# A change to a kernel

A Trainium2 kernel in raw Bass. Each change is traced through the code before it is run; then its result is given, and at the end why.

## The inputs

From the reference program:

~~~python
kernel_name = 'mk_decoder_preln_d1_seqx_r4_f136d1'
~~~

The reference program's inputs, by name, type and shape:

~~~text
x: float32 [4, 512, 256]
ctx_1024: float32 [4, 512, 256]
L0_attn_W_in: float32 [768, 256]
L0_attn_conv_w: float32 [384, 1, 4]
L0_attn_conv_b: float32 [384]
L0_attn_W_g: float32 [768, 384]
L0_attn_b_g: float32 [768]
L0_attn_forget_base: float32 [384]
L0_attn_W_out: float32 [256, 384]
L0_xattn_wq: float32 [256, 256]
L0_xattn_bq: float32 [256]
L0_xattn_wk: float32 [256, 256]
L0_xattn_bk: float32 [256]
L0_xattn_wv: float32 [256, 256]
L0_xattn_bv: float32 [256]
L0_xattn_wo: float32 [256, 256]
L0_xattn_bo: float32 [256]
L0_xattn_pos_bias: float32 [512, 512]
L0_xattn_gamma: float32 [256]
L0_xattn_beta: float32 [256]
L0_xattn_w1: float32 [256, 1024]
L0_xattn_b1: float32 [1024]
L0_xattn_w2: float32 [1024, 256]
L0_xattn_b2: float32 [256]
L0_ffn_wqkv: float32 [2, 256, 1536]
L0_ffn_q_scale: float32 [2, 64]
L0_ffn_k_scale: float32 [2, 64]
L0_ffn_wo: float32 [2, 512, 256]
L0_ffn_ln_g: float32 [2, 256]
L0_ffn_ln_b: float32 [2, 256]
L0_ffn_w1: float32 [2, 256, 1364]
L0_ffn_b1: float32 [2, 1364]
L0_ffn_w2: float32 [2, 682, 256]
L0_ffn_b2: float32 [2, 256]
~~~

## The kernel

This version passes the check below. Parts that the changes do not touch are left out, as marked.

~~~python
from contextlib import ExitStack
import concourse.bass as bass
from concourse import mybir
F32 = mybir.dt.float32
F32R = mybir.dt.float32r
ALU = mybir.AluOpType
ACT = mybir.ActivationFunctionType
AX_X = mybir.AxisListType.X
P = 128
NB, T, D = 4, 512, 256
TT = T // P
NT = NB * TT
# ... lines 13 to 18 left out
LAYERS, HEADS, DH = 2, 8, 64
INNER = HEADS * DH
KI = INNER // P
# ... lines 22 to 42 left out
def build(nc, stages, x, ctx_in, cols_in, rows_in, w_in, w_gate, w_out, wq, wk, wv, wo_x, pos_bias,
          w1_x, w2_x, lcols_in, qk_scale, rope, wqkv, wo_l, wm_l, out):
    with ExitStack() as ctx:
        def sb(name, shape, dt=F32, stack=ctx):
            return stack.enter_context(nc.sbuf_tensor(name, shape, dt))
# ... lines 48 to 53 left out
        minus_half = sb("minus_half", [P, 2 * HEADS])
# ... lines 55 to 58 left out
        rstd = sb("rstd", [P, TT])
        normed = sb("normed", [P, TT, D])
        t_hi = sb("t_hi", [P, KD, T], F32R)
        t_lo = sb("t_lo", [P, KD, T], F32R)
        lcols = sb("lcols", [P, LAYERS, NLCOL])
        inner = sb("inner", [P, NT, D])
        w_stage = sb("w_stage", [P, KD * 3 * INNER])
        st_scan = ExitStack()
        scanned = sb("scanned", [P, KR, T], stack=st_scan)
        st_scan.close()
        wo_sb = sb("wo_sb", [P, KI, D])
        qk_scale_sb = sb("qk_scale_sb", [P, LAYERS, 2, DH])
        rope_sb = sb("rope_sb", [P, 4, TT, DH])
        st12 = ExitStack()
        w_qkv_hi = sb("w_qkv_hi", [P, 3, KD, D], F32R, stack=st12)
        w_qkv_lo = sb("w_qkv_lo", [P, 3, KD, D], F32R, stack=st12)
        w_o = sb("w_o", [P, KD, D], stack=st12)
        st_in = ExitStack()
        w_in_hi = sb("w_in_hi", [P, KD, 2 * RH], F32R, stack=st_in)
        w_in_lo = sb("w_in_lo", [P, KD, 2 * RH], F32R, stack=st_in)
        w_gate_hi = sb("w_gate_hi", [P, KR, 2 * RH], F32R, stack=st_in)
        w_gate_lo = sb("w_gate_lo", [P, KR, 2 * RH], F32R, stack=st_in)
        st_in.close()
        emb = sb("emb", [P, NT, D], stack=st12)
        ew_t = sb("ew_t", [P, TT, T], stack=st12)
        ek = sb("ek", [P, KD, T], stack=st12)
        ekv = sb("ekv", [P, KD, T], stack=st12)
        eq = sb("eq", [P, KD, T], stack=st12)
        ew_stat = sb("ew_stat", [P, TT, 2], stack=st12)
        minus_bq = sb("minus_bq", [P, KD], stack=st12)
        kstat = sb("kstat", [P, KD, 3], stack=st12)
        st_bias = ExitStack()
        ew = sb("ew", [P, TT, T], stack=st_bias)
        st_bias.close()
        w_1_lo = sb("w_1_lo", [P, KD, FH], F32R, stack=st12)
        w_1_hi = sb("w_1_hi", [P, KD, FH], F32R, stack=st12)
        w_2 = sb("w_2", [P, KF, D], stack=st12)
        rows = sb("rows", [P, 4, D], stack=st12)
        st1 = ExitStack()
        w_out_sb = sb("w_out_sb", [P, KR, D], stack=st1)
        raw = sb("raw", [P, KR, TAPS - 1 + T], stack=st1)
        conv = sb("conv", [P, KR, T], stack=st1)
        conv_hi = sb("conv_hi", [P, KR, T], F32R, stack=st1)
        conv_lo = sb("conv_lo", [P, KR, T], F32R, stack=st1)
        gate_act = sb("gate_act", [P, 2, KR, T], stack=st1)
        th_in = sb("th_in", [P, KR, T], stack=st1)
        alpha = sb("alpha", [P, KR, T], stack=st1)
        beta = sb("beta", [P, KR, T], stack=st1)
        fb_tmp = sb("fb_tmp", [P, 3, KR], stack=st1)
        m4sp = sb("m4sp", [P, KR], stack=st1)
        half_bf = sb("half_bf", [P, 2 * KR], stack=st1)
        quarter = sb("quarter", [P, 1], stack=st1)
        st1.close()
        st2 = ExitStack()
        ek_tok = sb("ek_tok", [P, TT, D], stack=st2)
        ekv_tok = sb("ekv_tok", [P, TT, D], stack=st2)
        y = sb("y", [P, KD, T], stack=st2)
        mix = sb("mix", [P, TT, D], stack=st2)
        a_tok = sb("a_tok", [P, TT, D], stack=st2)
# ... lines 118 to 125 stand in the diff
        lrstd = sb("lrstd", [P, 2, TT], stack=st2)
        st2.close()
        st12.close()
        wqkv_hi = sb("wqkv_hi", [P, KD, 3 * INNER], F32R)
        wqkv_lo = sb("wqkv_lo", [P, KD, 3 * INNER], F32R)
        x_hi = sb("x_hi", [P, KD * (T + 1)], F32R)
# ... lines 132 to 137 stand in the diff
        wm_lo = sb("wm_lo", [P, WM_COLS], F32R)
        q_tok = sb("q_tok", [P, 2, INNER])
        k_tok = sb("k_tok", [P, 2, INNER])
        norms = sb("norms", [P, 3, 2 * HEADS])
        q_rnorm = sb("q_rnorm", [P, 4, HEADS])
        row_max = sb("row_max", [P, 2, HEADS])
        row_bias = sb("row_bias", [P, 2, HEADS])
        row_sum = sb("row_sum", [P, 2, HEADS])
        row_rsum = sb("row_rsum", [P, HEADS])
        v_tok = sb("v_tok", [P, TT, INNER])
# ... lines 148 to 162 stand in the diff
        hidden_lo = sb("hidden_lo", [P, KH - 1, T], F32R)
        (x0_in, xr_in, col_in, w1s_in, wg_in, wor_in, aft_in, ctx_sem, pos_in, mlp_in, rows_sem) = signals(
            "x0_in xr_in col_in w1s_in wg_in wor_in aft_in ctx_sem pos_in mlp_in rows_sem")
        (pool_ready, fb_step, fb_vec, ready_consts) = signals("pool_ready fb_step fb_vec ready_consts")
        (n_stats, n_aggr, n_eps, n_rstd, n_norm) = signals("n_stats n_aggr n_eps n_rstd n_norm")
        (a_tp, a_tp_out, a_full, a_thf, a_th, a_gelu, a_exp, a_sq, a_beta, a_raw, a_tap0, a_tap, a_conv,
         a_xs0, a_xs, a_scan, a_gh, a_o, a_res) = signals(
            "a_tp a_tp_out a_full a_thf a_th a_gelu a_exp a_sq a_beta a_raw a_tap0 a_tap a_conv "
            "a_xs0 a_xs a_scan a_gh a_o a_res")
        (e_band, e_max, e_neg, e_exp, e_tp, e_tp_out) = signals("e_band e_max e_neg e_exp e_tp e_tp_out")
        (b_emb, b_embo, b_tp, b_tp_out, b_full, b_kmax, b_kbias, b_ek, b_ekv, b_eq, b_tk, b_tk_out, b_aft, b_den,
         b_rec, b_y, b_o, b_mix, b_ta, b_ta_out, b_relu, b_f1, b_ab2, b_f2, b_sum, b_res) = signals(
            "b_emb b_embo b_tp b_tp_out b_full b_kmax b_kbias b_ek b_ekv b_eq b_tk b_tk_out b_aft b_den b_rec "
            "b_y b_o b_mix b_ta b_ta_out b_relu b_f1 b_ab2 b_f2 b_sum b_res")
        (l_stats, l_aggr, l_eps, l_rstd, l_mid, a_out, l_out) = signals(
            "l_stats l_aggr l_eps l_rstd l_mid a_out l_out")
        (n_inner, b_x2, out_sum) = signals("n_inner b_x2 out_sum")
        (c_zero, c_tab, c_lcols, c_xs, c_xt, c_xt_out, c_p, c_sq, c_v, c_ss, c_clip, c_rn, c_rq, c_rope, c_add,
         c_kn, c_t, c_kt, c_qe, c_qo, c_qk, c_tt, c_nb, c_ex, c_pt, c_pt_out, c_pv, c_ri, c_on, c_ot, c_ot_out,
         c_wo, c_res) = signals(
            "c_zero c_tab c_lcols c_xs c_xt c_xt_out c_p c_sq c_v c_ss c_clip c_rn c_rq c_rope c_add c_kn c_t "
            "c_kt c_qe c_qo c_qk c_tt c_nb c_ex c_pt c_pt_out c_pv c_ri c_on c_ot c_ot_out c_wo c_res")
        (d_shift, d_stats, d_aggr, d_eps, d_rstd, d_norm, d_tp, d_tp_out, d_w1, d_gelu, d_act, d_w2, d_res0) = signals(
            "d_shift d_stats d_aggr d_eps d_rstd d_norm d_tp d_tp_out d_w1 d_gelu d_act d_w2 d_res0")
        (rope_in, wqkv_in, wo_in, wm_in, wq_hi, wq_lo, wm_copied, wm_split, c_xt_lo, d_full, d_in_hi, d_in_lo,
         d_hi) = signals(
            "rope_in wqkv_in wo_in wm_in wq_hi wq_lo wm_copied wm_split c_xt_lo d_full d_in_hi d_in_lo d_hi")
        (out_sem,) = signals("out_sem")
        (win_hi, win_lo, wg_hi, wg_split, wx_in, wx_hi, wx_lo, ctx_last, a_tp_lo, a_conv_hi, a_conv_lo, b_tp_lo,
# ... lines 192 to 198 stand in the diff
        ov = out.rearrange("b (t p) d -> p (b t) d", p=P)
        cv = ctx_in.rearrange("b (t p) d -> p (b t) d", p=P)
        def wait_alone(engine, sem, value):
            engine.wait_ge(sem, value)
            if not isinstance(value, int):
                engine.nop(nofuse=True)
        @block.sync
        def _(sp):
            sp.dma_start(stream[:, 0:TT, :], xv[:, 0:TT, :]).then_inc(x0_in, 16)
            sp.dma_start(cols[:, :], cols_in).then_inc(col_in, 16)
            sp.dma_start(w_raw[:, 0:WIN_COLS], w_in.rearrange("p k n -> p (k n)")).then_inc(w1s_in, 16)
            sp.dma_start(w_raw[:, WIN_COLS:WIN_COLS + WG_COLS], w_gate.rearrange("p k n -> p (k n)"))\
                .then_inc(wg_in, 16)
            sp.dma_start(stream[:, TT:NT, :], xv[:, TT:NT, :]).then_inc(xr_in, 16)
            sp.dma_start(w_out_sb[:, :, :], w_out).then_inc(wor_in, 16)
            sp.dma_start(ew[:, :, :], pos_bias).then_inc(pos_in, 16)
            sp.dma_start(rows[:, :, :], rows_in).then_inc(rows_sem, 16)
            sp.dma_start(w_o[:, :, :], wo_x).then_inc(aft_in, 16)
            sp.dma_start(w_2[:, :, :], w2_x).then_inc(mlp_in, 16)
            sp.dma_start(lcols[:, :, :], lcols_in).then_inc(rope_in, 16)
            sp.wait_ge(win_lo, 2 * KD)
            sp.wait_ge(wg_split, KR)
            for i, src in enumerate((wq, wk, wv)):
                sp.dma_start(w_raw[:, i * KD * D:(i + 1) * KD * D], src.rearrange("p k n -> p (k n)"))\
                    .then_inc(wx_in, 16)
            sp.dma_start(w_raw[:, 3 * KD * D:3 * KD * D + KD * FH], w1_x.rearrange("p k n -> p (k n)"))\
                .then_inc(wx_in, 16)
            sp.wait_ge(a_full, 12 * (NB - 1) + 2 * KR)
            sp.dma_start(emb[:, 0:NT - TT, :], cv[:, 0:NT - TT, :]).then_inc(ctx_sem, 16)
            sp.wait_ge(a_full, 12 * NB)
            sp.dma_start(emb[:, NT - TT:NT, :], cv[:, NT - TT:NT, :]).then_inc(ctx_last, 16)
            def load_att(l):
                sp.dma_start(w_stage[:, :], wqkv[l].rearrange("p k n -> p (k n)")).then_inc(wqkv_in, 16)
                if l:
                    sp.wait_ge(c_wo, l * NT)
                sp.dma_start(wo_sb[:, :, :], wo_l[l]).then_inc(wo_in, 16)
            def load_mlp(l, b):
                sp.dma_start(w_stage[:, 0:WM_QUARTER], wm_l[l, :, b * WM_QUARTER:(b + 1) * WM_QUARTER])\
                    .then_inc(wm_in, 16)
            def shift(l, b):
                m = l * NB + b
                sp.wait_ge(c_res, l * NT + b * TT + TT)
                sp.wait_ge(d_norm, 8 * m)
                sp.dma_start(shifted[1:P, :, :], inner[0:P - 1, b * TT:(b + 1) * TT, P:D]).then_inc(d_shift, 16)
                sp.dma_start(shifted[0:1, 1:TT, :], inner[P - 1:P, b * TT:(b + 1) * TT - 1, P:D]).then_inc(d_shift, 16)
            sp.wait_ge(a_o, 2 * NB)
            sp.dma_start(rope_sb[:, :, :, :], rope).then_inc(rope_in, 16)
            sp.dma_start(qk_scale_sb[:, :, :, :], qk_scale).then_inc(rope_in, 16)
            load_att(0)
            for l in range(LAYERS):
                sp.wait_ge(wq_lo, 2 * 3 * (l + 1))
                for b in range(NB):
                    if b:
                        sp.wait_ge(wm_split, WM_PIECES * (l * NB + b))
                    load_mlp(l, b)
                shift(l, 0)
                if l < LAYERS - 1:
                    sp.wait_ge(wm_split, WM_PIECES * NB * (l + 1))
                    load_att(l + 1)
# ... lines 258 to 264 left out
        def _(pool):
# ... lines 266 to 313 left out
            def rstd_affine(i, s):
                wait_alone(pool, l_aggr, 4 * i + 4)
                pool.tensor_scalar(lveps[:, s, :], lmv[:, s, :, 1], 1.0, LN_EPS, ALU.mult, ALU.add)\
                    .then_inc(l_eps, 1)
                pool.wait_ge(l_eps, i + 1)
                pool.tensor_tensor(lrstd[:, s, :], lveps[:, s, :], minus_half[:, 0:TT], ALU.pow).then_inc(l_rstd, 1)
# ... lines 320 to 325 left out
            def add_out(b):
                pool.wait_ge(l_out, TT * b + TT)
                pool.tensor_tensor(stream[:, tiles(b), :], stream[:, tiles(b), :], mixed_out[:, :, :], ALU.add)\
                    .then_inc(b_x2, 1)
# ... lines 330 to 349 left out
            rstd_affine(0, 0)
            add_b2(0)
            def finish(b, nxt, norm2):
# ... lines 353 to 355 left out
                rstd_affine(2 * b + 1, 1)
                if nxt:
                    rstd_affine(2 * b + 2, 0)
                add_out(b)
                if nxt:
                    add_b2(b + 1)
                rstd_of(2 * b + NB + 3 if norm2 else b + 2 * NB)
            with pool.Fori(0, NB - 2) as b:
                finish(b, True, True)
            finish(NB - 2, True, False)
            def copy_tile(n, tile, par, batch_done):
                pool.wait_ge(b_res, batch_done)
                if not (isinstance(n, int) and n < 2):
                    wait_alone(pool, c_xt, n - 1)
                pool.tensor_copy(x_tile[:, par, :], inner[:, tile, :]).then_inc(c_xs, 1)
            def rotate(n, par):
                for i, dst in enumerate((q_tok, k_tok)):
                    pool.wait_ge(c_rope, 6 * n + 3 * i + 3)
                    if not (isinstance(n, int) and n < 2):
                        pool.wait_ge(c_t, 2 * n - 2)
                    pool.tensor_tensor(dst[:, par, :], rot[:, 2 * i, :], rot[:, 2 * i + 1, :], ALU.add)\
                        .then_inc(c_add, 1)
            def rnorm(n, w):
                pool.wait_ge(c_ss, n + 1)
                if not (isinstance(n, int) and n == 0):
                    wait_alone(pool, c_kn, n)
                pool.tensor_scalar(norms[:, 1, :], norms[:, 0, :], 1e-24, 1.0, ALU.max, ALU.mult).then_inc(c_clip, 1)
                pool.wait_ge(c_clip, n + 1)
                pool.tensor_tensor(norms[:, 2, :], norms[:, 1, :], minus_half[:, :], ALU.pow).then_inc(c_rn, 1)
                wait_alone(pool, c_rn, n + 1)
                pool.tensor_scalar(q_rnorm[:, w, :], norms[:, 2, 0:HEADS], QK_SCALE, 0.0, ALU.mult, ALU.add)\
                    .then_inc(c_rq, 1)
            def split_mlp_weights(l, b, piece):
                m = l * NB + b
                src = w_stage[:, piece * WM_PIECE:(piece + 1) * WM_PIECE]
                dst = bass.ds(b * WM_QUARTER + piece * WM_PIECE, WM_PIECE)
                wait_alone(pool, wm_in, 16 * m + 16)
                pool.tensor_copy(wm_hi[:, dst], src).then_inc(wm_copied, 1)
                pool.wait_ge(wm_copied, WM_PIECES * m + piece + 1)
                pool.tensor_tensor(wm_lo[:, dst], src, wm_hi[:, dst].bitcast(F32), ALU.subtract)\
                    .then_inc(wm_split, 1)
            def attention(n0, b, l, nxt):
                for w in range(TT):
                    if w == 0 or nxt:
                        copy_tile(n0 + w + 3, (b + (w + 3) // TT) * TT + (w + 3) % TT, (w + 3) % 2,
                                  l * NB + b + (w + 3) // TT + 1)
                    if w < 2 or nxt:
                        rotate(n0 + w + 2, w % 2)
                        rnorm(n0 + w + 2, (w + 2) % TT)
                    if w:
                        split_mlp_weights(l, b, w - 1)
            def mlp_rstd(m):
                wait_alone(pool, d_aggr, 4 * m + 4)
                pool.tensor_scalar(var_eps[:, :], mean_var[:, :, 1], 1.0, LN_EPS, ALU.mult, ALU.add)\
                    .then_inc(d_eps, 1)
                pool.wait_ge(d_eps, m + 1)
                pool.tensor_tensor(rstd[:, :], var_eps[:, :], minus_half[:, 0:TT], ALU.pow).then_inc(d_rstd, 1)
            pool.wait_ge(b_ta, KD * NB)
            pool.memset(x_hi[:, T:T + 1].bitcast(F32), 0.0).then_inc(c_zero, 1)
# ... lines 415 to 435 stand in the diff
                with pool.Fori(0, NB - 1) as b:
                    attention(n0 + b * TT, b, l, True)
                attention(n0 + (NB - 1) * TT, NB - 1, l, False)
                mlp_rstd(l * NB)
                with pool.Fori(0, NB - 1) as b:
                    mlp_rstd(l * NB + b + 1)
                if l < LAYERS - 1:
                    for w in range(3):
                        copy_tile(n0 + NT + w, w, w % 2, (l + 1) * NB + 1)
                    for w in range(2):
                        rotate(n0 + NT + w, w)
                        rnorm(n0 + NT + w, w)
            for b in range(NB):
                pool.wait_ge(b_res, NB * LAYERS + b + 1)
                pool.tensor_tensor(stream[:, tiles(b), :], stream[:, tiles(b), :], inner[:, tiles(b), :], ALU.add)\
                    .then_inc(out_sum, 1)
        @block.vector
        def _(dve):
            def norm(n, b, to_inner=False):
                for t in range(TT):
                    dve.bn_stats(stats[:, t, 0:6], stream[:, b * TT + t, :]).then_inc(n_stats, 1)
                for t in range(TT):
                    wait_alone(dve, n_stats, 4 * n + t + 1)
                    dve.bn_aggr(mean_var[:, t, :], stats[:, t, 0:6]).then_inc(n_aggr, 1)
                dve.wait_ge(n_rstd, n + 1)
                for t in range(TT):
                    dst = inner[:, b * TT + t, :] if to_inner else normed[:, t, :]
                    done = n_norm if not to_inner else n_inner if t < TT - 1 else b_res
                    dve.tensor_scalar(dst, stream[:, b * TT + t, :], mean_var[:, t, 0:1],
                                      rstd[:, t:t + 1], ALU.subtract, ALU.mult).then_inc(done, 1)
            def conv_low(b, j):
                dve.wait_ge(a_conv_hi, 3 * b + j + 1)
                dve.tensor_tensor(conv_lo[:, j, :], conv[:, j, :], conv_hi[:, j, :].bitcast(F32), ALU.subtract)\
                    .then_inc(a_conv_lo, 1)
            def conv_taps(b):
                for j in range(KR):
                    dve.wait_ge(a_tap0, 3 * b + j + 1)
                    for k in range(1, TAPS):
                        ins = dve.scalar_tensor_tensor(
                            conv[:, j, :], raw[:, j, TAPS - 1 - k:TAPS - 1 - k + T],
                            cols[:, C_CONVW + TAPS * j + TAPS - 1 - k:C_CONVW + TAPS * j + TAPS - k],
                            conv[:, j, :], ALU.mult, ALU.add)
                        if k < TAPS - 1:
                            ins.then_inc(a_tap, 1)
                            dve.wait_ge(a_tap, 6 * b + 2 * j + k)
                        else:
                            ins.then_inc(a_conv, 1)
                    if j:
                        conv_low(b, j - 1)
                conv_low(b, KR - 1)
            def low_part(b, out, done):
                for c in range(KD):
                    dve.wait_ge(out, KD * b + c + 1)
                    dve.tensor_tensor(t_lo[:, c, :], bank[c][:, :], t_hi[:, c, :].bitcast(F32), ALU.subtract)\
                        .then_inc(done, 1)
            def gated_input(b, j):
                dve.wait_ge(a_th, 3 * b + j + 1)
                dve.scalar_tensor_tensor(th_in[:, j, :], th_in[:, j, :], 1.0, conv[:, j, :], ALU.add,
                                         ALU.mult).then_inc(a_xs0, 1)
# ... lines 495 to 588 left out
            def add_mlp(b, h):
                dve.wait_ge(b_f2, 2 * b + h + 1)
                dve.tensor_tensor(a_b2[:, 2 * h:2 * h + 2, :], a_b2[:, 2 * h:2 * h + 2, :],
                                  bank[6 + h][:, :].rearrange("p (t d) -> p t d", t=2), ALU.add)\
                    .then_inc(b_sum, 1)
            def mlp_sum(b):
                dve.wait_ge(b_ab2, b + 1)
                for h in range(2):
                    add_mlp(b, h)
# ... lines 598 to 666 left out
            def mixing(b, norm2):
# ... lines 668 to 677 left out
                dve.wait_ge(b_x2, b)
                norm_affine(2 * b + 1, 1, a_b2, mixed_out, 2 * b + 2, l_out)
                dve.wait_ge(b_x2, b + 1)
# ... lines 681 to 698 left out
            def rope_products(n, w, i):
# ... lines 700 to 703 left out
                cos = rope_l[:, 2 * i, w:w + 1, :].to_broadcast([P, HEADS, DH])
# ... lines 705 to 707 left out
                for lo, other in ((0, DH // 2), (DH // 2, 0)):
                    sin = rope_l[:, 2 * i + 1, w:w + 1, lo:lo + DH // 2].to_broadcast([P, HEADS, DH // 2])
# ... lines 710 to 716 left out
            def norm_keys(n, par):
# ... lines 718 to 720 left out
                dve.tensor_tensor(k, k, norms[:, 2, HEADS:2 * HEADS].unsqueeze(2).to_broadcast([P, HEADS, DH]),
                                  ALU.mult).then_inc(c_kn, 1)
            def q_odd(n):
                dve.wait_ge(c_t, 2 * n + 2)
                dve.tensor_copy(q_heads[64:128, :, :].rearrange("p (c e) t -> p e c t", e=2)[:, 1, :, :],
# ... lines 726 to 740 left out
            def normalise(n, w):
# ... lines 742 to 745 left out
                dve.tensor_tensor(o_tok[:, :].rearrange("p (h d) -> p h d", d=DH),
                                  bank[3][:, :].rearrange("p (h d) -> p h d", d=DH),
                                  row_rsum[:, :].unsqueeze(2).to_broadcast([P, HEADS, DH]), ALU.mult)\
                    .then_inc(c_on, 1)
            def o_transposed(n):
                dve.wait_ge(c_ot, n + 1)
                dve.tensor_copy(o_t[:, :, :].rearrange("p c t -> p (c t)"), bank[2][:, :]).then_inc(c_ot_out, 1)
# ... lines 753 to 824 left out
            def split_qkv(l, i):
                for k in range(KD):
                    part = slice(i * INNER, (i + 1) * INNER)
# ... lines 828 to 830 left out
            def ahead(l, step):
                n0 = l * NT
                if step == 0:
                    tables(l)
                elif step == 1:
                    split_qkv(l, 0)
                elif step == 2:
                    split_qkv(l, 1)
                    for w in range(2):
                        x_low(n0 + w, w, bank[w][:, 0:D])
                elif step == 3:
                    split_qkv(l, 2)
                elif step == 4:
                    dve.wait_ge(c_tab, 6 * l + 6)
                    rope_products(n0, 0, 0)
                elif step == 5:
                    rope_products(n0, 0, 1)
                    sum_squares(n0)
                elif step == 6:
                    norm_keys(n0, 0)
                    rope_products(n0 + 1, 1, 0)
                elif step == 7:
                    rope_products(n0 + 1, 1, 1)
                    sum_squares(n0 + 1)
                else:
                    q_odd(n0)
                    x_low(n0 + 2, 2, bank[1][:, 0:D])
            def mlp(m, b, l, nxt):
                def low(j):
                    r = P if j < KH - 1 else HLAST
                    hi, lo = (hidden_hi[:, j, :], hidden_lo[:, j, :]) if j < KH - 1 else (last_hi, last_lo)
                    dve.wait_ge(d_hi, KH * m + j + 1)
                    dve.tensor_tensor(lo[0:r, :], hidden[0:r, j % 2, :], hi[0:r, :].bitcast(F32), ALU.subtract)\
                        .then_inc(d_act, 1)
                for j in range(KH):
                    r = P if j < KH - 1 else HLAST
                    dve.wait_ge(d_w1, 2 * (KH * m + j) + 2)
                    dve.wait_ge(d_gelu, KH * m + j + 1)
                    dve.scalar_tensor_tensor(hidden[0:r, j % 2, :], bank[3 + 2 * (j % 2)][0:r, :],
                                             lcols[0:r, l, L_B1A + j:L_B1A + j + 1], hidden[0:r, j % 2, :], ALU.add,
                                             ALU.mult).then_inc(d_full, 1)
                    if j:
                        low(j - 1)
                    if nxt:
                        if j < TT:
                            mlp_stats(m + 1, b + 1, j)
                        if j == TT:
                            mlp_aggr(m + 1)
                    elif l < LAYERS - 1 and j < 4:
                        ahead(l + 1, j)
                low(KH - 1)
                if nxt:
                    mlp_norm(m + 1, b + 1)
                    input_low(m + 1)
                elif l < LAYERS - 1:
                    ahead(l + 1, 4)
                    ahead(l + 1, 5)
                for h in range(2):
                    if h and not nxt and l < LAYERS - 1:
                        ahead(l + 1, 6)
                    dve.wait_ge(d_w2, TT * m + 2 * h + 2)
                    s = inner[:, bass.ds(b * TT + 2 * h, 2), :]
                    dve.tensor_tensor(s, s, bank[6 + h][:, :].rearrange("p (t d) -> p t d", t=2), ALU.add)\
                        .then_inc((d_res0, b_res)[h], 1)
            dve.wait_ge(rope_in, 48)
            dve.wait_ge(b_ta, KD * NB)
# ... lines 897 to 910 stand in the diff
                if l == 0:
                    dve.wait_ge(c_zero, C_ZERO)
                ahead(l, 8)
                masked(n0, 0, 0)
                masked(n0, 0, 1)
                if l == 0:
                    dve.wait_ge(b_x2, NB)
                    norm(3 * NB - 1, NB - 1, to_inner=True)
                with dve.Fori(0, NB - 1) as b:
                    attention(n0 + b * TT, b, l, True)
                attention(n0 + (NB - 1) * TT, NB - 1, l, False)
                with dve.Fori(0, NB - 1) as b:
                    mlp(l * NB + b, b, l, True)
                mlp(l * NB + NB - 1, NB - 1, l, False)
        @block.scalar
        def _(act):
            def transposed_out(b):
                for c in range(KD):
                    act.wait_ge(a_tp, 2 * b + c + 1)
                    act.activation(t_hi[:, c, :], bank[c][:, :], ACT.Copy).then_inc(a_tp_out, 1)
            def taps(b):
                for j in range(KR):
                    src = bank[2 + j % 4]
                    act.wait_ge(a_full, 12 * b + j + 1)
                    act.activation(raw[:, j, TAPS - 1:TAPS - 1 + T], src[:, :], ACT.Copy).then_inc(a_raw, 1)
                    act.activation(conv[:, j, :], src[:, :], ACT.Identity,
                                   bias=cols[:, C_CONVB + j:C_CONVB + j + 1],
                                   scale=cols[:, C_CONVW + TAPS * j + TAPS - 1:C_CONVW + TAPS * j + TAPS])\
                        .then_inc(a_tap0, 1)
            def gelu_gate(b):
                for j in range(KR):
                    act.wait_ge(a_full, 12 * b + KR + j + 1)
                    act.activation(gate_act[:, b % 2, j, :], bank[2 + (KR + j) % 4][:, :], ACT.Gelu).then_inc(a_gelu, 1)
            act.wait_ge(w1s_in, 16)
            for half in (1, 0):
                for k in range(KD):
                    part = slice(half * RH, (half + 1) * RH)
                    act.activation(w_in_hi[:, k, part], w_raw[:, 0:WIN_COLS].rearrange("p (k n) -> p k n", k=KD)[:, k, part],
                                   ACT.Copy).then_inc(win_hi, 1)
                if half:
                    transposed_out(0)
            act.wait_ge(col_in, 16)
            act.activation(minus_bq[:, :], cols[:, C_BQ:C_BQ + KD], ACT.Copy, scale=-1.0)
            act.activation(fb_tmp[:, 0, :], cols[:, C_FB:C_FB + KR], ACT.Abs).then_inc(fb_step, 1)
            act.wait_ge(fb_step, 1)
            act.activation(fb_tmp[:, 1, :], fb_tmp[:, 0, :], ACT.Exp, scale=-1.0).then_inc(fb_step, 1)
            act.wait_ge(fb_step, 2)
            act.activation(fb_tmp[:, 0, :], fb_tmp[:, 1, :], ACT.Ln, bias=1.0).then_inc(fb_step, 1)
            taps(0)
            gelu_gate(0)
            act.wait_ge(fb_vec, 4)
            def gates(b, nxt):
                act.wait_ge(a_scan, 3 * b)
                for j in range(KR):
                    act.wait_ge(a_full, 12 * b + 6 + 2 * j + 1)
                    act.activation(beta[:, j, :], bank[2 + (2 * j + 2) % 4][:, :], ACT.Tanh,
                                   bias=half_bf[:, j:j + 1], scale=0.5).then_inc(a_thf, 1)
                    act.wait_ge(a_full, 12 * b + 6 + 2 * j + 2)
                    act.activation(th_in[:, j, :], bank[2 + (2 * j + 3) % 4][:, :], ACT.Tanh,
# ... lines 970 to 1064 left out
            def q_even(n):
                act.wait_ge(c_t, 2 * n + 2)
                act.activation(q_heads[0:64, :, :].rearrange("p (c e) t -> p e c t", e=2)[:, 0, :, :],
# ... lines 1068 to 1127 left out
            def round_qkv(l, i):
                act.wait_ge(wqkv_in, 16 * l + 16)
                for k in range(KD):
                    part = slice(i * INNER, (i + 1) * INNER)
                    act.activation(wqkv_hi[:, k, part], w_stage[:, :].rearrange("p (k n) -> p k n", k=KD)[:, k, part],
                                   ACT.Copy).then_inc(wq_hi, 1)
            def ahead(l, step):
                n0 = l * NT
                if step < 3:
                    round_qkv(l, step)
                    if step == 1:
                        for w in range(2):
                            x_transposed(n0 + w, w, bank[w][:, 0:D])
                elif step < 5:
                    square(n0, step - 3)
                elif step == 5:
                    values(n0, 0)
                    square(n0 + 1, 0)
                    square(n0 + 1, 1)
                    values(n0 + 1, 1)
                else:
                    keys(n0, 0)
                    q_even(n0)
                    x_transposed(n0 + 2, 2, bank[1][:, 0:D])
            def mlp(m, l, nxt):
                for j in range(KH):
# ... lines 1154 to 1162 left out
                    if not nxt and l < LAYERS - 1 and j != 3:
                        ahead(l + 1, (0, 1, 2, None, 3, 4)[j])
                if nxt:
                    mlp_input(m + 1, l)
                elif l < LAYERS - 1:
                    ahead(l + 1, 5)
            act.wait_ge(b_ta, KD * NB)
            for step in range(6):
                ahead(0, step)
            act.wait_ge(c_zero, C_ZERO)
            for l in range(LAYERS):
                n0 = l * NT
                ahead(l, 6)
# ... lines 1176 to 1182 left out
        def _(pe):
# ... lines 1184 to 1337 left out
            def mlp_down_x(b, t):
                if t == 0:
                    pe.wait_ge(b_mix, 2 * b + 2)
                for k in range(KF):
                    if t == 0:
                        pe.wait_ge(b_relu, KF * b + k + 1)
                    ins = pe.matmul(bank[6 + t // 2][:, (t % 2) * D:(t % 2 + 1) * D],
                                    ff[:, k, t * P:(t + 1) * P], w_2[:, k, :], start=(k == 0), stop=(k == KF - 1))
                if t % 2:
                    ins.then_inc(b_f2, 1)
# ... lines 1348 to 1362 left out
            def mixing(b, norm2):
# ... lines 1364 to 1367 left out
                for t in range(TT):
                    mlp_down_x(b, t)
# ... lines 1370 to 1382 left out
            def qkv(n, w, i):
# ... lines 1384 to 1390 left out
                product(bank[i % 2][:, :], [
                    (x[:, k * T + w * P:k * T + (w + 1) * P], m[:, k, i * INNER:(i + 1) * INNER])
                    for k in range(KD)
                    for x, m in ((x_hi, wqkv_hi), (x_hi, wqkv_lo), (x_lo, wqkv_hi))]).then_inc(c_p, 1)
            def transpose_k(n, par, free):
# ... lines 1396 to 1398 left out
                for c in range(KI):
                    ins = pe.transpose(bank[2][:, c * P:(c + 1) * P], k_tok[:, par, c * P:(c + 1) * P], ident[:, :])
                ins.then_inc(c_t, 1)
            def transpose_q(n, par):
                pe.wait_ge(c_kt, n + 1)
                for c in range(KI):
                    ins = pe.transpose(bank[2][:, c * P:(c + 1) * P], q_tok[:, par, c * P:(c + 1) * P], ident[:, :])
                ins.then_inc(c_t, 1)
            def score(n, w, i):
# ... lines 1408 to 1414 left out
                for e in range(2):
                    nk = (w + 1) * P - k0
                    ins = pe.matmul(bank[6 + i % 2][:, e * 2 * P:e * 2 * P + nk], q_heads[:, 2 * i + e, :],
# ... lines 1418 to 1443 left out
            def transpose_o(n, free):
# ... lines 1445 to 1447 left out
                for c in range(KI):
                    ins = pe.transpose(bank[2][:, c * P:(c + 1) * P], o_tok[:, c * P:(c + 1) * P], ident[:, :])
                ins.then_inc(c_ot, 1)
            def project_o(n):
                pe.wait_ge(c_ot_out, n + 1)
                for k in range(KI):
                    ins = pe.matmul(bank[2][:, 0:D], o_t[:, k, :], wo_sb[:, k, :], start=(k == 0), stop=(k == KI - 1))
# ... lines 1455 to 1503 left out
                    ins.then_inc(d_tp, 1)
            w1_hi, w1_lo = (w[:, 0:W1_COLS].rearrange("p (k n) -> p k n", k=KD) for w in (wm_hi, wm_lo))
            w2_hi, w2_lo = (w[:, W1_COLS:W1_COLS + W2_COLS].rearrange("p (k n) -> p k n", k=KH)
                            for w in (wm_hi, wm_lo))
            def mlp_up(m, j):
                if j == 0:
                    pe.wait_ge(d_in_lo, 2 * m + 2)
                r = P if j < KH - 1 else HLAST
                for g, c0 in enumerate((HID, 0)):
                    if j >= 2:
                        pe.wait_ge((d_gelu, d_full)[g], KH * m + j - 1)
                    product(bank[2 + 2 * (j % 2) + g][0:r, :], [
                        (w[:, k, c0 + j * P:c0 + j * P + r], h[:, k, :]) for k in range(KD)
                        for w, h in ((w1_hi, t_hi), (w1_hi, t_lo), (w1_lo, t_hi))]).then_inc(d_w1, 1)
            def mlp_down(m, t):
                if t % 2 == 0:
                    pe.wait_ge((d_res0, b_res)[t // 2], m if t == 0 else m + NB)
                for k in range(KH):
                    if t == 0:
                        pe.wait_ge(d_act, KH * m + k + 1)
                    r = P if k < KH - 1 else HLAST + 1
                    hi, lo = (hidden_hi[:, k, :], hidden_lo[:, k, :]) if k < KH - 1 else (last_hi, last_lo)
                    for h, w in ((hi, w2_hi), (hi, w2_lo), (lo, w2_hi)):
                        ins = pe.matmul(bank[6 + t // 2][:, (t % 2) * D:(t % 2 + 1) * D],
                                        h[0:r, t * P:(t + 1) * P], w[0:r, k, :], start=(k == 0 and w is w2_hi and h is hi),
                                        stop=(k == KH - 1 and h is lo))
                ins.then_inc(d_w2, 1)
            def ahead(l, step):
                n0 = l * NT
                if step == 0:
                    for w in range(2):
                        transpose_x(n0 + w, w, bank[w][:, 0:D], [])
                elif step <= 6:
                    w, i = divmod(step - 1, 3)
                    if step == 1:
                        pe.wait_ge(c_xt_lo, n0 + 2)
                    if w == 0:
                        pe.wait_ge(wq_lo, 6 * l + 2 * i + 2)
                    qkv(n0 + w, w, i)
                else:
                    transpose_k(n0, 0, [])
                    transpose_q(n0, 0)
                    transpose_x(n0 + 2, 0, bank[1][:, 0:D], [(c_rope, 6 * (n0 + 1) + 6)])
            def mlp(m, l, nxt):
                also = not nxt and l < LAYERS - 1
                for j in range(KH):
                    mlp_up(m, j)
                    if also and j in (1, 3, 4):
                        ahead(l + 1, (1, 3, 4).index(j))
                for t in range(TT):
                    mlp_down(m, t)
                    if nxt and t == 1:
                        transpose_mlp(m + 1)
                    if also:
                        ahead(l + 1, 3 + t)
            transpose_a(NB - 1)
            mlp_up_x(NB - 1, False)
            ahead(0, 0)
            mlp_down_x(NB - 1, 0)
# ... lines 1563 to 1570 stand in the diff
                n0 = l * NT
                ahead(l, 7)
                pe.wait_ge(wo_in, 16 * l + 16)
                if l == 0:
                    pe.wait_ge(b_sum, 2 * NB)
                else:
                    pe.wait_ge(b_res, NB * (l + 1))
                score(n0, 0, 0)
                score(n0, 0, 1)
                with pe.Fori(0, NB - 1) as b:
                    attention(n0 + b * TT, l, True)
                attention(n0 + (NB - 1) * TT, l, False)
                pe.wait_ge(wm_split, WM_PIECES * NB * (l + 1))
                pe.wait_ge(c_res, NT * (l + 1))
                with pe.Fori(0, NB - 1) as b:
                    mlp(l * NB + b, l, True)
                mlp(l * NB + NB - 1, l, False)
def _chunks(w):
    k, n = w.shape
    return w.reshape(k // P, P, n).transpose(1, 0, 2)
def _columns(v):
    return v.reshape(-1, P).T
def kernel(**inputs):
    import numpy as np
    import concourse.bacc as _bacc
    from concourse.bass_utils import run_bass_kernel_spmd as _run
    a = {k: np.asarray(v) for k, v in inputs.items()}
    f32 = np.float32
    cols = np.concatenate([
        _chunks(a["L0_attn_conv_w"].reshape(RH, TAPS)).reshape(P, KR * TAPS),
        _columns(a["L0_attn_conv_b"]), _columns(a["L0_attn_b_g"]), _columns(a["L0_attn_forget_base"]),
        _columns(a["L0_xattn_bq"]), _columns(a["L0_xattn_bk"]), _columns(a["L0_xattn_bv"]),
        _columns(a["L0_xattn_b1"])], axis=1)
    rows = np.broadcast_to(np.stack([a["L0_xattn_bo"], a["L0_xattn_gamma"], a["L0_xattn_beta"],
                                     a["L0_xattn_b2"]]), (P, 4, D))
    def hid_columns(v):
        full = np.zeros((KH * P,), f32)
        full[:HID] = v
        return _columns(full)
    lcols = np.stack([np.concatenate([
        _columns(a["L0_ffn_ln_g"][l]), _columns(a["L0_ffn_ln_b"][l]),
        hid_columns(a["L0_ffn_b1"][l][:HID]), hid_columns(a["L0_ffn_b1"][l][HID:])], axis=1)
        for l in range(LAYERS)], axis=1)
    qk_scale = np.broadcast_to(np.stack([a["L0_ffn_q_scale"], a["L0_ffn_k_scale"]], axis=1), (P, LAYERS, 2, DH))
    half = np.arange(0, DH, 2, dtype=f32)
    pos = np.arange(T, dtype=f32)
    inv_freq = (f32(1.0) / f32(10000.0) ** (half / f32(DH))).astype(f32)
    freqs = pos[:, None] * inv_freq[None, :]
    freqs = np.concatenate([freqs, freqs], axis=-1)
    base = (half + f32(0.4 * DH)) / f32(1.4 * DH)
    power = (pos - f32(T // 2)) / f32(P // 2)
    scale = (base[None, :] ** power[:, None]).astype(f32)
    scale = np.concatenate([scale, scale], axis=-1)
    sign = np.concatenate([-np.ones(DH // 2, f32), np.ones(DH // 2, f32)])
    cos, sin = np.cos(freqs), np.sin(freqs) * sign
    rope = np.stack([cos * scale, sin * scale, cos / scale, sin / scale]).astype(f32)
    rope = rope.reshape(4, TT, P, DH).transpose(2, 0, 1, 3)
    w2 = np.zeros((LAYERS, KH * P, D), f32)
    w2[:, :HID] = a["L0_ffn_w2"]
# ... lines 1630 to 1653 left out
~~~

## The check

Each version is built for the chip and then run in the instruction-level simulator with its race detector on. The run must end, and the outputs must be finite and agree with the reference within bounds. A version can fail by a data race, a semaphore race, a deadlock, NaN or inf, wrong values, a read of memory that it has not written, or a refusal by the build. The simulator fills memory that was never written with NaN and refuses most reads of bytes that still belong to an earlier tile.

## Change 1, to the kernel above

~~~diff
--- before.py
+++ after.py
@@ -118,8 +118,8 @@
         a_hi = sb("a_hi", [P, KD, T], F32R, stack=st2)
         a_lo = sb("a_lo", [P, KD, T], F32R, stack=st2)
         a_b2 = sb("a_b2", [P, TT, D], stack=st2)
+        mixed_out = sb("mixed_out", [P, TT, D], stack=st2)
         ff = sb("ff", [P, KF, T], stack=st2)
-        mixed_out = sb("mixed_out", [P, TT, D], stack=st2)
         lstats = sb("lstats", [P, 2, TT, 6], stack=st2)
         lmv = sb("lmv", [P, 2, TT, 2], stack=st2)
         lveps = sb("lveps", [P, 2, TT], stack=st2)
@@ -132,6 +132,7 @@
         x_lo = sb("x_lo", [P, KD * (T + 1)], F32R)
         x_tile = sb("x_tile", [P, 2, D])
         rope_l = sb("rope_l", [P, 4, TT, DH])
+        q_heads = sb("q_heads", [P, HEADS, P])
         squares = sb("squares", [P, 2, INNER])
         rot = sb("rot", [P, 4, INNER])
         wm_hi = sb("wm_hi", [P, WM_COLS], F32R)
@@ -148,15 +149,14 @@
         last_hi = sb("last_hi", [P, T], F32R)
         last_lo = sb("last_lo", [P, T], F32R)
         shifted = sb("shifted", [P, TT, P])
-        q_heads = sb("q_heads", [P, HEADS, P])
         h_t = sb("h_t", [P, KD, T])
         st_att = ExitStack()
+        o_tok = sb("o_tok", [P, INNER], stack=st_att)
+        o_t = sb("o_t", [P, KI, P], stack=st_att)
         k_t = sb("k_t", [P, KI, T], stack=st_att)
         scores = sb("scores", [P, 2, 2, 2 * P], stack=st_att)
         probs = sb("probs", [P, 2, 2, 2 * P], stack=st_att)
         probs_t = sb("probs_t", [P, 2, 4, P], stack=st_att)
-        o_tok = sb("o_tok", [P, INNER], stack=st_att)
-        o_t = sb("o_t", [P, KI, P], stack=st_att)
         st_att.close()
         hidden = sb("hidden", [P, 2, T])
         hidden_hi = sb("hidden_hi", [P, KH - 1, T], F32R)
@@ -192,7 +192,7 @@
          b_ta_lo) = signals(
             "win_hi win_lo wg_hi wg_split wx_in wx_hi wx_lo ctx_last a_tp_lo a_conv_hi a_conv_lo b_tp_lo b_ta_lo")
         w_raw = inner[:, :, :].rearrange("p n d -> p (n d)")
-        C_ZERO = 6
+        C_ZERO = 3
         tiles = lambda b: bass.ts(b, TT) if not isinstance(b, int) else slice(b * TT, (b + 1) * TT)
         block = ctx.enter_context(nc.Block())
         xv = x.rearrange("b (t p) d -> p (b t) d", p=P)
@@ -415,21 +415,21 @@
             pool.memset(x_lo[:, T:T + 1].bitcast(F32), 0.0).then_inc(c_zero, 1)
             copy_tile(0, 0, 0, 1)
             copy_tile(1, 1, 1, 1)
+            pool.memset(q_heads[:, :, :], 0.0).then_inc(c_zero, 1)
+            rstd_affine(2 * NB - 1, 1)
             rotate(0, 0)
             rnorm(0, 0)
-            rstd_affine(2 * NB - 1, 1)
+            add_out(NB - 1)
             copy_tile(2, 2, 0, 1)
-            rotate(1, 1)
-            rnorm(1, 1)
-            add_out(NB - 1)
-            pool.memset(q_heads[:, :, :], 0.0).then_inc(c_zero, 1)
-            pool.wait_ge(c_zero, 3)
+            pool.wait_ge(b_x2, NB)
             pool.memset(last_hi[32:64, :].bitcast(F32), 1.0).then_inc(c_zero, 1)
             pool.wait_ge(c_zero, 4)
             pool.memset(last_lo[32:64, :].bitcast(F32), 0.0).then_inc(c_zero, 1)
             pool.wait_ge(c_zero, 5)
             pool.memset(shifted[0:1, 0, :], 0.0).then_inc(c_zero, 1)
             pool.wait_ge(c_zero, 6)
+            rotate(1, 1)
+            rnorm(1, 1)
             rstd_of(3 * NB - 1)
             for l in range(LAYERS):
                 n0 = l * NT
@@ -897,14 +897,14 @@
             for step in range(4):
                 ahead(0, step)
             dve.wait_ge(b_ab2, NB)
+            add_mlp(NB - 1, 0)
             ahead(0, 4)
-            add_mlp(NB - 1, 0)
-            ahead(0, 5)
             add_mlp(NB - 1, 1)
             lstat(2 * NB - 1, 1, a_b2, b_sum, 2 * NB - 2)
-            ahead(0, 6)
+            ahead(0, 5)
             dve.wait_ge(b_x2, NB - 1)
             norm_affine(2 * NB - 1, 1, a_b2, mixed_out, 2 * NB - 1, l_out)
+            ahead(0, 6)
             for l in range(LAYERS):
                 n0 = l * NT
                 ahead(l, 7)
@@ -1563,8 +1563,8 @@
             mlp_down_x(NB - 1, 1)
             ahead(0, 1)
             mlp_down_x(NB - 1, 2)
+            mlp_down_x(NB - 1, 3)
             ahead(0, 2)
-            mlp_down_x(NB - 1, 3)
             for step in range(3, 7):
                 ahead(0, step)
             for l in range(LAYERS):
~~~

### Trace

1. Hunks in order.
- H1: `mixed_out` and `ff` swap places in st2.
- H2/H3: `q_heads` moves up to just after `rope_l`; `o_tok`, `o_t` move before `k_t` in st_att.
- H4: `C_ZERO` 6 to 3 (waits on ACT and DVE).
- H5, Pool: the `q_heads` memset moves up behind `copy_tile(1,...)`; `rstd_affine(7,1)` and `add_out(3)` move earlier; `wait_ge(c_zero, 3)` becomes `wait_ge(b_x2, NB)`; `rotate(1,1)`, `rnorm(1,1)` move behind the memsets.
- H6, DVE: `add_mlp`, `lstat`, `norm_affine` move ahead of steps 4, 5, 6.
- H7, PE: `mlp_down_x(3,3)` moves ahead of `ahead(0,2)`.

2. Aliasing. After `st12.close()` the later tensors reuse the st12 bytes. Sizes in KiB per partition, with D=256 giving KD=2: w_qkv_hi 6, w_qkv_lo 6, w_o 2, so `emb` (16) spans 14–30, `ew_t` 30–38, `ek`, `ekv`, `eq` 38–50. Second layout: wqkv_hi 0–12, wqkv_lo 12–24, x_hi and x_lo about 4 each to 32, x_tile to 34, rope_l to 38, `q_heads` (8×128×4 B = 4) at about 38–42. So `q_heads` now lies on `ek`, or on `ew`/`ew_t` bytes nearby.

3. Does the early memset overwrite live data? It stands after `pool.wait_ge(b_ta, KD * NB)` = 8, the last batch's transposes of a. By its name and place in PE order (`transpose_a(NB - 1)` follows the mixing), the users of `ek` precede it in the dependency chain. The lines using `ek` are left out. The w_1 and a_* tensors still live at that point lie above 50 KiB.

4. Shift of later tensors: `squares`, `rot`, `wm_hi` up to `shifted` move up by 4 KiB. `squares` and `rot` were 38–50 and are now 42–54. `rot` thus reaches 50–54, which holds the small stats and `w_1_lo` (allocated after `st_bias.close()`). `rot` is first written by `rope_products(0,0,0)` in DVE step 4, now placed after `add_mlp(3,0)`, whose wait `b_f2 >= 7` is met by `mlp_down_x(3,1)`; PE issued `mlp_up_x(NB - 1)`, the reader of w_1, before it. The Trainium skill (PSUM — Partial Sum Buffer) states that matmuls start and complete in program order, so this overlap is ordered. KR, FH, WM_COLS and HID are left out, so overlaps of `q_tok`, `v_tok`, `last_hi` with st2 cannot be formed; `last_*` memsets are now behind `b_x2 >= 4`, after the last st2 read on Pool.

5. Deadlock test. Pool: `rstd_affine(7,1)` waits `l_aggr >= 32` from DVE `lstat(7)`. DVE reaches it after `add_mlp(3,1)` (`b_f2 >= 8`, PE `mlp_down_x(3,3)`) and `ahead(0,4)` (qkv step 1, issued earlier). PE's waits before that include `c_xs`, `c_xt_lo >= 2`, `wq_lo >= 2`, all produced before. `rotate(0,0)` needs `c_rope` 3 and 6: DVE steps 4 and 5, both before `norm_affine`. `add_out(3)` needs `l_out >= 16` from `norm_affine`, which needs `l_rstd` 8, already produced. DVE step 6 needs `c_rn` from `rnorm(0,0)`, issued before `add_out`. `rotate(1,1)` needs `c_rope` 9 and 12 from steps 6 and 7; step 8 needs `c_zero >= 3`, issued early. No cycle appears.

6. Banks 6/7: `mlp_down_x(3,3)` writes bank 7, read by `add_mlp(3,1)` under `b_f2 >= 8`; qkv uses banks 0 and 1. Unchanged pairing.

7. Count of `c_zero`: x_hi memset 1, x_lo memset 2, q_heads memset 3, last_hi 4, last_lo 5, shifted 6. Before the change Pool ran `wait_ge(c_zero, 3)` before issuing increment 4. Now ACT (`act.wait_ge(c_zero, C_ZERO)`) and DVE wait for 3. Could increment 4 stand in for a missing third? Pool no longer waits on 3 directly. Between the q_heads memset and the last_hi memset Pool waits on its own later instructions: `l_eps >= 8`, `c_clip >= 1`, `c_rn >= 1`, `b_x2 >= 4`. The Trainium skill (GPSIMD Engine Reference) says each Q7 core runs its share in strict order and an instruction completes only when all eight are done, so completion of `add_out(3)` implies every core finished its share of the memset. The last_hi memset issues only afterwards; value 3 comes from the first three.

8. Does waiting for 3 still cover `last_hi`, `last_lo`, `shifted`? Pool waits `c_zero >= 6` itself, then runs `rotate(1,1)`, `rnorm(1,1)`, `rstd_of(11)`. DVE's `norm(11,...)` waits `n_rstd >= 12` from that last one, before any MLP work on DVE. ACT and PE reach the MLP through attention, which depends on `c_add`/`c_rq` of tile 1. Covered transitively.

9. `q_heads` writers `q_even(0)` and `q_odd(0)` follow the waits for 3. `add_out(3)` then `norm(11)` on DVE is guarded by `b_x2 >= NB`. `o_tok`/`o_t` now sit 4 KiB lower in st_att, first written in attention, after `b_sum`; `k_t` sits 4 KiB higher, written by `keys(0,0)` on ACT, whose wait for 3 no longer implies `add_out(3)`. `rotate(0,0)` still follows `l_aggr >= 32`, but `a_b2` and `mixed_out` are live until `norm_affine` and `add_out`. The swap of H1 lowers `mixed_out`; `ff` is dead after `b_f2 = 8`, which precedes `lstat`. Whether `k_t` touches `mixed_out` needs sizes that are left out.

10. No certain fault is found. The riskiest new accesses are the early `k_t` write over st2 bytes and the loosened `c_zero` wait, closed by `pool.wait_ge(b_x2, NB)`. A race through unseen aliasing stays possible; a pass is forecast.

Verdict before the run: it passes the check (chance of passing: 62 in 100).

### Result

The version failed with a data race.

~~~text
RaceCondition: Serialization hazard (Pool instruction with Q7 core 2 writing SBUF partitions 32-47 then Pool instruction with Q7 core 0 writing SBUF partitions 32-47): the earlier instruction is Pool instruction #108 and engine Pool is only synchronized with Pool instructions through #107 when the current instruction issues; two Q7 cores both reading, or both writing, the same 16 SBUF partitions at the same time can corrupt data and hang the Pool engine (seen on trn2 hardware). Make the Pool engine wait for the earlier instruction's completion before it issues the current one.
Earlier instruction:
I-405 :  PL TensorCopy wait:S[c_xt]>=1 out=[dt.float32@x_tile_set:[[512, 128], [1, 256]]] in=[dt.float32@inner_set+512:[[4096, 128], [1, 256]]]  update:S[c_xs]++1
Current instruction:
I-407 :  PL Memset wait:S[b_x2]>=4 out=[dt.float32@last_hi_set+16384:[[512, 32], [1, 512]]] mode=Const constant=1065353216  update:S[c_zero]++1
~~~

## Trying a fix

The earlier instruction, #108, is `copy_tile(2, 2, 0, 1)`: its output starts at partition 0, so Q7 core 2 writes partitions 32-47. The current one is `pool.memset(last_hi[32:64, :]...)`: cores are counted from its start partition, so core 0 writes 32-47. The change placed `copy_tile(2, 2, 0, 1)` after `add_out(NB - 1)` and replaced `pool.wait_ge(c_zero, 3)` by `pool.wait_ge(b_x2, NB)`. Reaching 4 proves only `add_out`, #107, complete; the copy behind it is uncovered. A repair can supply completion of the copy. Copies 0, 1 and 2 each add one to `c_xs`, so a wait for 3 names it and leaves the new order alone. The later memsets, and the `rotate` behind them, already wait for `c_zero` 4, 5 and 6.

~~~diff
--- before.py
+++ after.py
@@ -423,4 +423,5 @@
             copy_tile(2, 2, 0, 1)
             pool.wait_ge(b_x2, NB)
+            pool.wait_ge(c_xs, 3)
             pool.memset(last_hi[32:64, :].bitcast(F32), 1.0).then_inc(c_zero, 1)
             pool.wait_ge(c_zero, 4)
~~~

The memset now issues after #108 completes. The fourth `c_xs` increment is issued by Pool later, in `attention`, so it cannot disturb the count. The copy needs `b_res >= 1` and `c_xt >= 1`, both of which Pool already awaited in the same place, so no new cycle arises. The `b_x2` wait stays. The remaining risk is a hidden second fault: `k_t`, `q_tok` or other moved tensors over live st2 bytes, whose sizes are partly left out. A pass is likelier than not. Chance of passing: 82 in 100.

The patched version passed the check.

The pass confirms the cause: `pool.wait_ge(c_xs, 3)` holds the memset until the copy is complete; the patched version was not run on a chip. The patch cures the fault and keeps every line of the change. It gives up only the overlap of the copy's completion with the memset. The forecast's worry about `k_t` and `q_tok` rested on left-out sizes; the check reported nothing there. No other printed place needs mending.

## Why change 1 failed

The rule comes from the message: two Q7 cores must not both read, or both write, the same 16 partitions at once, even in different tensors; here both write, to `x_tile` and `last_hi`. The Trainium skill (GPSIMD Engine Reference) agrees that consecutive Pool instructions are no barrier between cores. In the original kernel `pool.wait_ge(c_zero, 3)` named the `q_heads` memset, the instruction directly before the `last_hi` memset.

The message reports corruption and hangs on trn2; the check is a simulator run, not a chip run.

The trace in hindsight. Step 7 stopped short: what it states about the count holds, but it asked only whether `c_zero` could reach 3 by the wrong increment, and step 10 called the wait "closed by `pool.wait_ge(b_x2, NB)`". Step 1 never noted that `copy_tile(2, 2, 0, 1)` now stands between `add_out` and that wait.

The printed code showed it: the original waits on the preceding instruction before each memset on part of the partitions and after the last (`c_zero` 3, 4, 5, 6), though these touch unrelated tensors.

One number in step 9 is also false: `o_tok`/`o_t` sit 20 KiB lower in st_att (8+4+4+4), not 4. Its word "still" is false too: before the change `rotate(0, 0)` stood ahead of `rstd_affine(2 * NB - 1, 1)`, so only the new order puts it behind `l_aggr >= 32`. Its `k_t` suspicion remains open to the reader of the sizes, but the patched version has the same layout and `C_ZERO = 3`, and the check did not report it.

To carry over. When Pool instructions are reordered or a Pool self-wait is replaced, count the Q7 cores of each instruction from the start partition of its operand. Where two Pool instructions give the same 16 partitions to different cores, both reading or both writing, a wait or an explicit drain between them must cover the completion of the earlier one, even if they touch different tensors and other Pool instructions stand between them. This applies both before and after a shifted instruction such as the one on `[32:64]`.
